# A change to a kernel

A Trainium2 kernel in raw Bass for eight cores. Each change is traced through the code before it is run; then its result is given, and at the end why.

## The inputs

From the reference program:

~~~python
kernel_name = 'mk_sandwich_d2_jaxref_1024_06e271'
~~~

The reference program's inputs, by name, type and shape, before any split over the cores:

~~~text
L0_attn_x: float32 [8, 2048, 1024]
L0_attn_W_qkv: float32 [1024, 3072]
L0_attn_b_qkv: float32 [3072]
L0_attn_W_vconv: float32 [1024, 3]
L0_ffn_W1: float32 [4096, 1024]
L0_ffn_b1: float32 [4096]
L0_ffn_W2: float32 [1024, 4096]
L0_ffn_b2: float32 [1024]
L1_attn_basis: float32 [1024, 256]
L1_attn_q_coeffs: float32 [256, 256]
L1_attn_k_coeffs: float32 [256, 256]
L1_attn_v_coeffs: float32 [256, 256]
L1_attn_o_coeffs: float32 [256, 256]
L1_attn_decay_logit: float32 []
L1_attn_out_scale: float32 []
L1_ffn_ln1_w: float32 [1024]
L1_ffn_ln1_b: float32 [1024]
L1_ffn_ln2_w: float32 [1024]
L1_ffn_ln2_b: float32 [1024]
L1_ffn_smha_sim: float32 [1024, 8]
L1_ffn_smha_gates: float32 [8]
L1_ffn_q_proj: float32 [8, 1024, 128]
L1_ffn_k_proj: float32 [8, 1024, 128]
L1_ffn_v_proj: float32 [8, 1024, 128]
L1_ffn_o_proj: float32 [8, 128, 1024]
L1_ffn_moe_sim: float32 [1024, 8]
L1_ffn_moe_gates: float32 [8]
L1_ffn_w1: float32 [8, 1024, 1024]
L1_ffn_w2: float32 [8, 1024, 1024]
~~~

## The kernel

This version passes the check below. Parts that the changes do not touch are left out, as marked.

~~~python
import numpy as np
from contextlib import ExitStack
import concourse.bass as bass
import concourse.mybir as mybir
from concourse.bass_utils import run_bass_kernel_spmd
F32 = mybir.dt.float32
BF16 = mybir.dt.bfloat16
AF = mybir.ActivationFunctionType
ALU = mybir.AluOpType
AX = mybir.AxisListType
T = 2048
D = 1024
NT = T // 128
ND = D // 128
EPS = 1e-5
REG1 = 40960
REG2 = 73728
REG3 = 106496
REG4 = 139264
REG5 = 172032
WS = 204800
INPUT_SPECS = [
# ... lines 23 to 53 left out
    def __init__(self, eng, sem):
        self.eng = eng
        self.sem = sem
        self.n = 0
    def link(self, ins):
        self.n += 1
        ins.then_inc(self.sem, 1)
        self.eng.wait_ge(self.sem, self.n)
def build():
    nc = bass.Bass("TRN2", target_bir_lowering=False)
    inp = {}
    for name, shape in INPUT_SPECS:
        inp[name] = nc.dram_tensor(name, shape, F32, kind="ExternalInput").ap()
    out = nc.dram_tensor("out", [T, D], F32, kind="ExternalOutput").ap()
    w1t_sc = nc.dram_tensor("w1t_sc", [4 * D, D], BF16, kind="Internal").ap()
    w2t_sc = nc.dram_tensor("w2t_sc", [D, 4 * D], BF16, kind="Internal").ap()
    x1_sc = nc.dram_tensor("x1_sc", [T, D], F32, kind="Internal").ap()
    x4_sc = nc.dram_tensor("x4_sc", [T, D], F32, kind="Internal").ap()
    def sem(name):
        return nc.alloc_semaphore(name)
    def sb(name, shape, dtype):
        return nc.alloc_sbuf_tensor(name, shape, dtype)
    def at(name, shape, dtype, offset):
        return nc.alloc_sbuf_tensor_at(name, shape, dtype, offset=offset)
    def ps(scope, name, shape, dtype):
        return scope.enter_context(nc.psum_tensor(name, shape, dtype))
    idbf = sb("idbf", [128, 128], BF16)
# ... lines 81 to 83 left out
    sm = sb("sm", [128, 16], F32)
    ssum = sb("ssum", [128, 2], F32)
    sq_scr = sb("sq_scr", [128, D], F32)
    bqkv_row = sb("bqkv_row", [1, 3 * D], BF16)
    wv_pp = sb("wv_pp", [128, 24], F32)
    asums = sb("asums", [128, 64], F32)
    taus = sb("taus", [128, 4], F32)
    tot_sb = sb("tot_sb", [1, 2], F32)
# ... lines 92 to 95 left out
    b1_pp = sb("b1_pp", [128, 32], F32)
# ... lines 97 to 104 left out
    sim_b = [sb("sim1_b", [128, 64], BF16), sb("sim2_b", [128, 64], BF16)]
# ... lines 106 to 114 left out
    idf32 = sb("idf32", [128, 128], F32)
# ... lines 116 to 119 left out
    a1ln = at("a1ln", [128, D], BF16, REG1 - 4096)
    tmd = at("tmd", [128, D], BF16, REG1 - 2048)
    b2_bc = at("b2_bc", [128, D], F32, REG1 - 4096)
    NSLOT, NSLOT1 = 6, 2
    tw = at("tw", [128, NSLOT * 1024], F32, REG1)
    tw1 = at("tw1", [128, NSLOT1 * 1024], F32, REG5)
    absd = at("absd", [128, 1024], BF16, REG5 + NSLOT1 * 4096)
    thr = at("thr", [128, 1024], F32, REG1 + 24576)
    wtb = [at("wtb%d" % k, [128, 1024], BF16, REG1 + 28672 + 2048 * k) for k in range(2)]
# ... lines 129 to 143 left out
    act_fm = at("act_fm", [128, ND * T], BF16, REG3)
    xt2 = at("xt2", [128, 2 * D], F32, WS)
    tmb = at("tmb", [128, D], BF16, WS + 16384)
    w1c = [at("w1c%d" % k, [128, 8 * 1024], BF16, (REG1, REG2)[k]) for k in range(2)]
    w2c = [at("w2c%d" % k, [128, 8 * 1024], BF16, (REG1, REG2)[k] + 16384) for k in range(2)]
    hf = [at("hf%d" % k, [128, 8 * 512], BF16, WS + 8192 * k) for k in range(2)]
    xr = [at("xr0", [128, D], F32, WS + 16384), sq_scr]
# ... lines 151 to 189 left out
        ps_b0 = ps(z, "ps_b0", [128, 4], F32)
# ... lines 191 to 198 left out
    with ExitStack() as z:
        ps_h = [ps(z, "ps_h%d" % k, [128, 1024], F32) for k in range(2)]
        ps_y = [ps(z, "ps_y%d" % k, [128, 512], F32) for k in range(4)]
# ... lines 202 to 227 left out
    s_fence = sem("fence")
# ... lines 229 to 231 left out
    s_abs = sem("abs_summed")
    s_t = [sem("p2_loaded%d" % k) for k in range(NSLOT)]
    s_wt = sem("ternary_made")
    s_ts = [sem("ternary_stored%d" % k) for k in range(2)]
    s_tsum, s_ttot, s_tscl, s_tbc = sem("tau_sums"), sem("tau_totals"), sem("tau_scaled"), sem("tau_bcast")
# ... lines 237 to 245 left out
        sem(n) for n in ("p_transposed", "p_evicted", "diag_made", "dw_made", "dw_transposed",
                         "dw_evicted", "av_psum", "av_evicted")]
    s_x2 = [sem("xt2_loaded%d" % k) for k in range(2)]
    s_x2add = sem("x2_added")
    s_rows, s_x1 = sem("ffn_biases"), sem("x1_stored")
    s_w1 = [sem("w1t_loaded%d" % k) for k in range(2)]
    s_w2 = [sem("w2t_loaded%d" % k) for k in range(2)]
    s_h, s_hev, s_y, s_yadd = sem("h_psum"), sem("h_gelu"), sem("y_psum"), sem("y_added")
    s_yst, s_yvar, s_yr, s_yb, s_xb, s_x2y = [
        sem(n) for n in ("y_half_stats", "y_var", "y_rstd", "y_shift", "x1_shifted", "x2_made")]
    s_xr = [sem("x1_loaded%d" % k) for k in range(2)]
    s_l1, s_sig, s_cl, s_lnd, s_cb2, s_bc = [
        sem(n) for n in ("l1_loaded", "sigmoids", "decay_clamped", "decay_log", "scal_psum", "scal_bcast")]
# ... lines 259 to 262 left out
        sem(n) for n in ("l1s_psum", "l1s_decayed", "l1s_transposed", "l1s_evicted", "l1r_psum",
                         "l1r_evicted", "l1o_psum", "l1o_evicted")]
    s_x4add, s_x4 = sem("x4_added"), sem("x4_stored")
    s_dcon, s_d0, s_nsq, s_npt, s_nmx, s_nr, s_nb, s_nbe, s_gb, s_d0d = [
        sem(n) for n in ("d_consts", "d_loaded", "sim_squares", "sim_norm_psum", "sim_norm_max", "sim_rnorm",
                         "sim_bcast_psum", "sim_bcast", "gate_bcast_psum", "gate_bcast")]
    s_gps, s_gev, s_gmx, s_grs, s_grelu, s_gexp2, s_grw, s_grt, s_grev = [
        sem(n) for n in ("gate_psum", "gate_evicted", "gate_max", "gate_rnorm", "gate_relu", "gate_exp",
                         "gate_rw", "gate_transposed", "gate_rw_evicted")]
    s_pq, s_bcp, s_bce, s_n1e, s_moa, s_moaev = [
        sem(n) for n in ("proj_loaded", "rw_bcast_psum", "rw_bcast", "n1e_made", "moa_psum", "moa_evicted")]
# ... lines 274 to 276 left out
        sem(n) for n in ("moe_i_psum", "moe_gelu", "moe_scaled", "moe_m_psum", "moe_added")]
# ... lines 278 to 288 left out
    b0_at = [[] for _ in range(NT)]
    todo = list(range(66))
    for i in range(NT):
        for _ in range(6 if i else 3):
            if todo:
                b0_at[i].append(todo.pop(0))
# ... lines 295 to 298 left out
    def outln_ap(i):
        return bass.AP(q_fm, 128 * i, [[ND * T, 128], [T, ND], [1, 128]])
    def sq_like(src):
        if len(src.ap) == 2:
            return sq_scr[:]
        return bass.AP(sq_scr, 0, [[D, 128], [128, ND], [1, 128]])
    def xrow(i):
        return X2[:, i * D:(i + 1) * D]
    def ln_stats_dve(v, ch, n, col, src, f=None):
        m, va, r = st(0, col), st(16, col), st(32, col)
        ax = AX.X if len(src.ap) == 2 else AX.XY
        ins = v.tensor_reduce(m, src, ax, ALU.add)
        if f is not None:
            ins = v.tensor_copy(st(48, col), f)
        ch.link(ins)
        v.wait_ge(s_sq, n + 1)
        v.tensor_reduce(va, sq_like(src), ax, ALU.add).then_inc(s_lnred, 1)
        v.wait_ge(s_lnred, n + 1)
        if f is not None:
            v.tensor_scalar(m, m, st(48, col), 1.0 / D, ALU.mult, ALU.mult)
            ch.link(v.tensor_mul(r, st(48, col), st(48, col)))
            ch.link(v.tensor_scalar(va, va, r, 1.0 / D, ALU.mult, ALU.mult))
        else:
            ch.link(v.tensor_scalar_mul(m, m, 1.0 / D))
            ch.link(v.tensor_scalar_mul(va, va, 1.0 / D))
        ch.link(v.tensor_mul(r, m, m))
        v.tensor_sub(va, va, r).then_inc(s_stat, 1)
    def ln_square_pool(g, n, src):
        if n > 0:
            g.wait_ge(s_lnred, n)
        g.tensor_tensor(sq_like(src), src, src, ALU.mult).then_inc(s_sq, 1)
    def rstd_act(s, ch, stats, c0, c1):
        s.wait_ge(s_stat, stats)
        ch.link(s.activation(lnst[:, 32 + c0:32 + c1], lnst[:, 16 + c0:16 + c1], AF.Ln, bias=eps_t[:, 0:1]))
        s.activation(lnst[:, 32 + c0:32 + c1], lnst[:, 32 + c0:32 + c1], AF.Exp, scale=-0.5).then_inc(s_rstd, 1)
    def st(base, col):
        return lnst[:, base + col:base + col + 1]
    def ln_apply_dve(v, ch, col, src, dst, scaled=False):
        m, r = st(0, col), st(32, col)
        ch.link(v.scalar_tensor_tensor(m, m, -1.0, r, ALU.mult, ALU.mult))
        if scaled:
            ch.link(v.tensor_mul(r, r, st(48, col)))
        return v.tensor_scalar(dst, src, r, m, ALU.mult, ALU.add)
    def transposes_pe(t, n, src, ps_t):
        t.wait_ge(s_app, n + 1)
        if n > 0:
            t.wait_ge(s_trev, n)
        for c in range(ND):
            ins = t.transpose(ps_t[:, c * 128:(c + 1) * 128], src[:, c * 128:(c + 1) * 128], idbf[:])
        ins.then_inc(s_tr, 1)
    def transposes_evict_dve(v, n, i, ps_t, dst):
        v.wait_ge(s_tr, n + 1)
        for c in range(ND):
            ins = v.tensor_copy(dst[:, c * T + i * 128:c * T + (i + 1) * 128], ps_t[:, c * 128:(c + 1) * 128])
        ins.then_inc(s_trev, 1)
    def ln_pass_dve(v, ch, ln0, rs, ap0, src_of, buf, ps_t, dst, with_stats=True):
        if with_stats:
            for i in range(NT):
                ln_stats_dve(v, ch, ln0 + i, i, src_of(i))
        v.wait_ge(s_rstd, rs + 1)
        for i in range(NT):
            if ap0 + i > 0:
                v.wait_ge(s_tr, ap0 + i)
            ln_apply_dve(v, ch, i, src_of(i), buf[:]).then_inc(s_app, 1)
            transposes_evict_dve(v, ap0 + i, i, ps_t, dst)
    def fence(eng, k):
        eng.drain().then_inc(s_fence, 1)
        eng.wait_ge(s_fence, 4 * k)
    def tensor_program(t):
# ... lines 368 to 403 left out
        def scores(i):
            W = 128 * (i + 1)
            for b in range(nblk[i]):
                w0, w1 = b * 512, min(W, b * 512 + 512)
                if i > 0 and b < nblk[i - 1]:
                    t.wait_ge(s_sev, cblk[i - 1] + b + 1)
                for kc in range(ND):
                    ins = t.matmul(ps_s[b][:, 0:w1 - w0], q_fm[:, kc * T + i * 128:kc * T + (i + 1) * 128],
                                   k_fm[:, kc * T + w0:kc * T + w1], start=(kc == 0), stop=(kc == ND - 1))
                ins.then_inc(s_sps, 1)
        scores(0)
        for i in range(NT):
            if i + 1 < NT:
                scores(i + 1)
            if i == 0:
# ... lines 419 to 421 left out
                t.wait_ge(s_tscl, 1)
                t.matmul(ps_b0[:, 2:4], ones_f[:], tot_sb[0:1, 0:2], start=True, stop=True).then_inc(s_tbc, 1)
            t.wait_ge(s_exp, i + 1)
            for bg in range(ngrp[i]):
# ... lines 426 to 451 left out
        for i in range(NT):
            transposes_pe(t, TR_B + i, tmb, ps_tr)
        fence(t, 5)
        def ffn_inner(n):
            c, g_ = n // 4, n % 4
            if g_ == 0:
                t.wait_ge(s_w1[c % 2], 128 * (c // 2 + 1))
            for ipr in range(4):
                k = 4 * n + ipr
                if k >= 2:
                    t.wait_ge(s_hev, 2 * (k - 1))
                for half in range(2):
                    ic = 2 * ipr + half
                    for dc in range(ND):
                        ins = t.matmul(ps_h[ipr % 2][:, half * 512:(half + 1) * 512],
                                       w1c[c % 2][:, dc * 1024 + ic * 128:dc * 1024 + (ic + 1) * 128],
                                       act_fm[:, dc * T + g_ * 512:dc * T + (g_ + 1) * 512],
                                       start=(dc == 0), stop=(dc == ND - 1))
                    ins.then_inc(s_h, 1)
        def ffn_outer(n):
            c, g_ = n // 4, n % 4
            if g_ == 0:
                t.wait_ge(s_w2[c % 2], 128 * (c // 2 + 1))
            t.wait_ge(s_hev, 8 * (n + 1))
            for u in range(4):
                for half in range(2):
                    k = 8 * n + 2 * u + half
                    if k >= 4:
                        t.wait_ge(s_yadd, k - 3)
                    for ic in range(ND):
                        ins = t.matmul(ps_y[k % 4][:], hf[n % 2][:, ic * 512 + u * 128:ic * 512 + (u + 1) * 128],
                                       w2c[c % 2][:, ic * 1024 + half * 512:ic * 1024 + (half + 1) * 512],
                                       start=(ic == 0), stop=(ic == ND - 1))
                    ins.then_inc(s_y, 1)
        ffn_inner(0)
        for n in range(1, 16):
            ffn_inner(n)
            ffn_outer(n - 1)
        ffn_outer(15)
        fence(t, 6)
        t.wait_ge(s_lnd, 1)
        t.matmul(ps_c0[:, 0:1], ones_f[:], scl[0:1, 3:4], start=True, stop=True)
        t.matmul(ps_c0[:, 1:2], ones_f[:], scl[0:1, 1:2], start=True, stop=True).then_inc(s_cb2, 1)
        t.wait_ge(s_l1, 144)
        for n in range(32):
# ... lines 497 to 501 left out
            else:
                x, c, h = (n - 16) // 4, (n - 16) // 2 % 2, n % 2
                src = cf_b[:, x * 512 + c * 256 + h * 128:x * 512 + c * 256 + (h + 1) * 128]
            t.transpose(ps_trC[:, 0:128], src, idbf[:]).then_inc(s_ctr, 1)
        t.wait_ge(s_ctev, 32)
        t.wait_ge(s_bc, 1)
# ... lines 508 to 631 left out
        for g_ in range(4):
# ... lines 633 to 653 left out
        for i in range(NT):
            W = 128 * (i + 1)
# ... lines 656 to 689 left out
        for g_ in range(4):
# ... lines 691 to 740 left out
    def vector_program(v):
        ch = Chain(v, s_dvc)
# ... lines 743 to 761 left out
        for c in range(ND):
# ... lines 763 to 766 left out
            v.scalar_tensor_tensor(cbuf[:, 0:T - 1], vc[:, 1:T], wv_pp[:, c * 3 + 2:c * 3 + 3],
                                   cbuf[:, 0:T - 1], ALU.mult, ALU.add).then_inc(s_cb, 1)
            for half in range(2):
                v.wait_ge(s_ct, 2 * c + half + 1)
# ... lines 771 to 776 left out
        for i in range(NT):
            W = 128 * (i + 1)
# ... lines 779 to 785 left out
            v.wait_ge(s_mask, i + 1)
            v.reduce_max(sm[:, 8:9], S_sb[:, 0:W], AX.X, negate=True).then_inc(s_max, 1)
            for k in b0_at[i]:
                if k == 0:
                    v.wait_ge(s_abs, 64)
                    v.tensor_reduce(sm[:, 9:10], asums[:, 0:32], AX.X, ALU.add)
                    v.tensor_reduce(sm[:, 10:11], asums[:, 32:64], AX.X, ALU.add).then_inc(s_tsum, 1)
                    v.wait_ge(s_ttot, 1)
                    ch.link(v.tensor_scalar_mul(tot_sb[0:1, 0:2], ps_b0[0:1, 0:2], 1.0 / (4096 * D)))
                    v.tensor_scalar(tot_sb[0:1, 0:2], tot_sb[0:1, 0:2], 1e-8, 0.5,
                                    ALU.max, ALU.mult).then_inc(s_tscl, 1)
                    v.wait_ge(s_tbc, 1)
                    v.tensor_copy(taus[:, 0:1], ps_b0[:, 2:3])
                    v.tensor_copy(taus[:, 2:3], ps_b0[:, 3:4])
                    v.tensor_scalar_mul(taus[:, 1:2], ps_b0[:, 2:3], -1.0)
                    ch.link(v.tensor_scalar_mul(taus[:, 3:4], ps_b0[:, 3:4], -1.0))
                elif k >= 2:
                    col = k - 2
                    m, slot = col // 32, col % NSLOT
                    twa = tw[:, slot * 1024:(slot + 1) * 1024]
                    v.wait_ge(s_t[slot], 16 * (col // NSLOT + 1))
                    if col > 0:
                        v.wait_ge(s_wt, col)
                    ch.link(v.tensor_scalar(thr[:], twa, taus[:, 2 * m + 1:2 * m + 2], 1.0, ALU.is_ge, ALU.subtract))
                    if col >= 2:
                        v.wait_ge(s_ts[col % 2], 16 * (col // 2))
                    v.scalar_tensor_tensor(wtb[col % 2][:], twa, taus[:, 2 * m:2 * m + 1], thr[:],
                                           ALU.is_gt, ALU.add).then_inc(s_wt, 1)
# ... lines 814 to 841 left out
        for i in range(NT):
            xa = xt2[:, (i % 2) * D:(i % 2 + 1) * D]
            v.wait_ge(s_x2[i % 2], 16 * (i // 2 + 1))
            v.tensor_add(xrow(i), xa, outln_ap(i)).then_inc(s_x2add, 1)
            v.wait_ge(s_x2add, i + 1)
            ln_stats_dve(v, ch, LN_B + i, i, xrow(i))
        ln_pass_dve(v, ch, LN_B, RS_B, AP_B, xrow, tmb, ps_tr, act_fm, with_stats=False)
        fence(v, 5)
        def y_shift(i):
            o = i % 2
            v.wait_ge(s_yr, i + 1)
            v.scalar_tensor_tensor(brs[:, 3 * o + 2:3 * o + 3], bmv[:, 2 * o:2 * o + 1], -1.0,
                                   brs[:, 3 * o + 1:3 * o + 2], ALU.mult, ALU.mult).then_inc(s_yb, 1)
        def x2_make(i):
            o = i % 2
            v.wait_ge(s_xb, i + 1)
            v.scalar_tensor_tensor(xrow(i), xrow(i), brs[:, 3 * o + 1:3 * o + 2], xr[o][:],
                                   ALU.mult, ALU.add).then_inc(s_x2y, 1)
        v.wait_ge(s_rows, 32)
        v.wait_ge(s_x1, 256)
        for n in range(16):
            c, g_ = n // 4, n % 4
            for u in range(4):
                i = g_ * 4 + u
                o = i % 2
                for half in range(2):
                    k = 8 * n + 2 * u + half
                    dd = X2[:, i * D + half * 512:i * D + (half + 1) * 512]
                    v.wait_ge(s_y, k + 1)
                    if c == 0:
                        v.tensor_add(dd, ps_y[k % 4][:], b2_bc[:, half * 512:(half + 1) * 512]).then_inc(s_yadd, 1)
                    else:
                        v.wait_ge(s_yadd, k - 31)
                        v.tensor_add(dd, dd, ps_y[k % 4][:]).then_inc(s_yadd, 1)
                if c == 3:
                    v.wait_ge(s_yadd, 8 * n + 2 * u + 2)
                    if i >= 2:
                        v.wait_ge(s_x2y, i - 1)
# ... lines 880 to 997 left out
        def affine(wcol):
            v.wait_ge(s_trev, 16 * (4 if wcol == 0 else 5))
            for c in range(ND):
                ch.link(v.tensor_scalar(act_fm[:, c * T:(c + 1) * T], act_fm[:, c * T:(c + 1) * T],
                                        lnw_pp[:, wcol * 8 + c:wcol * 8 + c + 1],
                                        lnw_pp[:, (wcol + 1) * 8 + c:(wcol + 1) * 8 + c + 1], ALU.mult, ALU.add))
# ... lines 1004 to 1038 left out
        for g_ in range(4):
# ... lines 1040 to 1059 left out
        for i in range(NT):
            W = 128 * (i + 1)
# ... lines 1062 to 1084 left out
        for g_ in range(4):
# ... lines 1086 to 1139 left out
    def scalar_program(s):
        ch = Chain(s, s_acc)
        def abs_sum(k):
            slot = k % NSLOT1
            s.wait_ge(s_u[slot], 16 * (k // NSLOT1 + 1))
            if k > 0:
                s.wait_ge(s_abs, k)
            s.activation(absd[:], tw1[:, slot * 1024:(slot + 1) * 1024], AF.Abs,
                         accum_out=asums[:, k:k + 1]).then_inc(s_abs, 1)
        s.wait_ge(s_vconst, 1)
        for k in range(32):
# ... lines 1151 to 1157 left out
        for i in range(NT):
            W = 128 * (i + 1)
# ... lines 1160 to 1167 left out
        rstd_act(s, ch, 48, 0, 16)
        for i in range(NT):
            s.dma_start(out=x1_sc[i * 128:(i + 1) * 128, :], in_=xrow(i)).then_inc(s_x1, 16)
        fence(s, 5)
        s.wait_ge(s_rows, 32)
        def x1_shift(i):
            o = i % 2
            s.wait_ge(s_xr[o], 16 * (i // 2 + 1))
            s.wait_ge(s_yb, i + 1)
            s.activation(xr[o][:], xr[o][:], AF.Identity, bias=brs[:, 3 * o + 2:3 * o + 3]).then_inc(s_xb, 1)
        for n in range(16):
            c, g_ = n // 4, n % 4
            if n >= 2:
                s.wait_ge(s_y, 8 * (n - 1))
            for ic in range(8):
                s.wait_ge(s_h, 8 * n + ic + 1)
                s.activation(hf[n % 2][:, ic * 512:(ic + 1) * 512],
                             ps_h[ic // 2 % 2][:, (ic % 2) * 512:(ic % 2 + 1) * 512], AF.Gelu,
                             bias=b1_pp[:, c * 8 + ic:c * 8 + ic + 1]).then_inc(s_hev, 1)
                if n >= 14 and ic % 2 == 1:
                    x1_shift(4 * (n - 14) + ic // 2)
        for i in range(8, 16):
# ... lines 1190 to 1214 left out
        def gating_act(mi):
            s.wait_ge(s_gmx, mi + 1)
            ch.link(s.activation(glst[:], glst[:], AF.Ln))
            s.activation(glst[:], glst[:], AF.Exp, scale=-0.5).then_inc(s_grs, 1)
            for i in range(NT):
                s.wait_ge(s_grelu, 16 * mi + i + 1)
                s.activation(t8b[:], lgb[:], AF.Exp).then_inc(s_gexp2, 1)
# ... lines 1222 to 1226 left out
        for i in range(NT):
            W = 128 * (i + 1)
# ... lines 1229 to 1242 left out
        for e in range(8):
            for g_ in range(4):
                for ipr in range(4):
# ... lines 1246 to 1248 left out
                    s.activation(scaled[:, ipr * 1024:(ipr + 1) * 1024], ps_i5[ipr % 2][:],
                                 AF.Gelu).then_inc(s_mg, 1)
                    ni += 1
        fence(s, 21)
        rstd_act(s, ch, 144, 0, 16)
    def gpsimd_program(g):
        ch = Chain(g, s_poc)
        g.dma_start(out=bqkv_row[:], in_=inp["L0_attn_b_qkv"]).then_inc(s_pro, 16)
        g.dma_start(out=wv_pp[:].rearrange("p (c k) -> p c k", k=3),
                    in_=inp["L0_attn_W_vconv"].rearrange("(c p) k -> p c k", p=128)).then_inc(s_pro, 16)
        ch.link(g.iota(idbf[:], [[1, 128]], base=0, channel_multiplier=-1, allow_small_or_imprecise_dtypes=True))
        ch.link(g.tensor_single_scalar(idbf[:], idbf[:], 0.0, ALU.is_equal))
        g.tensor_scalar_mul(nidbf[:], idbf[:], -1.0).then_inc(s_gid, 1)
        ch.link(g.memset(mhalf[:], -0.5))
        g.dma_start(out=b1_pp[:], in_=inp["L0_ffn_b1"].rearrange("one (c p) -> p (one c)", p=128),
                    allow_slow_non_contiguous=True).then_inc(s_rows, 16)
        g.dma_start(out=b2_bc[:], in_=inp["L0_ffn_b2"].broadcast_to([128, D])).then_inc(s_rows, 16)
        g.dma_start(out=xstage[:].rearrange("p (i d) -> p i d", i=NT),
                    in_=inp["L0_attn_x"].rearrange("(i p) d -> p i d", p=128)).then_inc(s_xa, 16)
        g.wait_ge(s_xa, 16)
        for i in range(NT):
# ... lines 1270 to 1280 left out
        W1s = w1t_sc.rearrange("(c p) d -> p c d", p=128)
        W2s = w2t_sc.rearrange("(c p) d -> p c d", p=128)
        for i in range(NT):
# ... lines 1284 to 1287 left out
            for k in b0_at[i]:
                if k >= 2:
                    col = k - 2
                    if col < 32:
                        dst = W1s[:, col:col + 1, :]
                    else:
                        c, h = (col - 32) // 4, (col - 32) % 4
                        dst = W2s[:, c:c + 1, h * 1024:(h + 1) * 1024]
                    g.wait_ge(s_wt, col + 1)
                    g.dma_start(out=dst, in_=wtb[col % 2][:].rearrange("p (c d) -> p c d", c=1)
                                ).then_inc(s_ts[col % 2], 16)
# ... lines 1299 to 1301 left out
        for i in range(NT):
            g.wait_ge(s_x2add, i + 1)
            ln_square_pool(g, LN_B + i, xrow(i))
        fence(g, 5)
        for i in range(NT):
# ... lines 1307 to 1311 left out
        fence(g, 6)
        g.dma_start(out=scl[0:1, 0:1], in_=inp["L1_attn_decay_logit"]).then_inc(s_l1, 16)
        g.dma_start(out=scl[0:1, 1:2], in_=inp["L1_attn_out_scale"]).then_inc(s_l1, 16)
        g.dma_start(out=g8s[0:1, 0:8], in_=inp["L1_ffn_smha_gates"]).then_inc(s_l1, 16)
        g.dma_start(out=g8s[0:1, 8:16], in_=inp["L1_ffn_moe_gates"]).then_inc(s_l1, 16)
        g.dma_start(out=basis_b[:].rearrange("p (c b) -> p c b", c=8),
                    in_=inp["L1_attn_basis"].rearrange("(c p) b -> p c b", p=128)).then_inc(s_l1, 16)
        for x, name in enumerate("qkvo"):
            g.dma_start(out=cf_b[:, x * 512:(x + 1) * 512].rearrange("p (c b) -> p c b", c=2),
                        in_=inp["L1_attn_%s_coeffs" % name].rearrange("(c p) b -> p c b", p=128)).then_inc(s_l1, 16)
        g.wait_ge(s_cwev, 26)
        g.iota(dio[:], [[1, 4096]], base=-1920, channel_multiplier=-1,
               allow_small_or_imprecise_dtypes=True).then_inc(s_gio, 1)
        fence(g, 7)
        for i in range(NT):
# ... lines 1327 to 1384 left out
    def sync_program(q):
        W1r = inp["L0_ffn_W1"].rearrange("(c p) d -> p c d", p=128)
        W2r = inp["L0_ffn_W2"].rearrange("(c p) d -> p c d", p=128)
        def wsrc(b):
            if b < 32:
                return W1r[:, b:b + 1, :]
            c, h = (b - 32) // 4, (b - 32) % 4
            return W2r[:, c:c + 1, h * 1024:(h + 1) * 1024]
        for k in range(64):
            slot = k % NSLOT1
            if k >= NSLOT1:
                q.wait_ge(s_abs, k - NSLOT1 + 1)
            q.dma_start(out=tw1[:, slot * 1024:(slot + 1) * 1024].rearrange("p (c d) -> p c d", c=1),
                        in_=wsrc(k)).then_inc(s_u[slot], 16)
        q.wait_ge(s_qev, 96)
        for k in range(64):
            slot = k % NSLOT
            if k >= NSLOT:
                q.wait_ge(s_wt, k - NSLOT + 1)
            q.dma_start(out=tw[:, slot * 1024:(slot + 1) * 1024].rearrange("p (c d) -> p c d", c=1),
                        in_=wsrc(k)).then_inc(s_t[slot], 16)
        q.wait_ge(s_fence, 16)
        for i in range(NT):
            if i >= 2:
                q.wait_ge(s_x2add, i - 1)
            q.dma_start(out=xt2[:, (i % 2) * D:(i % 2 + 1) * D],
                        in_=inp["L0_attn_x"][i * 128:(i + 1) * 128, :]).then_inc(s_x2[i % 2], 16)
        q.wait_ge(s_ts[0], 512)
        q.wait_ge(s_ts[1], 512)
        for c in range(4):
            if c == 1:
                q.wait_ge(s_fence, 20)
            if c >= 2:
                q.wait_ge(s_h, 32 * (c - 1))
            for dc in range(8):
                q.dma_start(out=w1c[c % 2][:, dc * 1024:(dc + 1) * 1024],
                            in_=w1t_sc[c * 1024:(c + 1) * 1024, dc * 128:(dc + 1) * 128],
                            transpose=True).then_inc(s_w1[c % 2], 16)
            if c >= 2:
                q.wait_ge(s_y, 32 * (c - 1))
            for ic in range(8):
                q.dma_start(out=w2c[c % 2][:, ic * 1024:(ic + 1) * 1024],
                            in_=w2t_sc[:, c * 1024 + ic * 128:c * 1024 + (ic + 1) * 128],
                            transpose=True).then_inc(s_w2[c % 2], 16)
        q.wait_ge(s_x1, 256)
        for i in range(NT):
            if i >= 2:
                q.wait_ge(s_x2y, i - 1)
            q.dma_start(out=xr[i % 2][:], in_=x1_sc[i * 128:(i + 1) * 128, :]).then_inc(s_xr[i % 2], 16)
        for i in range(NT):
            q.wait_ge(s_x4add, i + 1)
            q.dma_start(out=x4_sc[i * 128:(i + 1) * 128, :], in_=xrow(i)).then_inc(s_x4, 16)
        q.wait_ge(s_x4, 256)
        q.wait_ge(s_fence, 84)
        for i in range(NT):
            if i >= 2:
# ... lines 1441 to 1459 left out
def shard_inputs(inputs, core):
    m = {}
    for name, shape in INPUT_SPECS:
        v = np.asarray(inputs[name])
        if name == "L0_attn_x":
            v = np.ascontiguousarray(v[core])
        m[name] = np.ascontiguousarray(
            v.astype(np.float32, copy=False).reshape(shape))
    return m
def kernel(**inputs):
    nc = build()
    in_maps = [shard_inputs(inputs, c) for c in range(8)]
    res = run_bass_kernel_spmd(nc, in_maps, core_ids=list(range(8)))
    return np.stack([res.results[c]["out"] for c in range(8)], axis=0)
~~~

## The check

Each version is built for the chip and then run in the instruction-level simulator with its race detector on. The run must end, and the outputs must be finite and agree with the reference within bounds. A version can fail by a data race, a semaphore race, a deadlock, NaN or inf, wrong values, a read of memory that it has not written, or a refusal by the build. The simulator fills memory that was never written with NaN and refuses most reads of bytes that still belong to an earlier tile.

## Change 1, to the kernel above

~~~diff
--- before.py
+++ after.py
@@ -65,8 +65,6 @@
     for name, shape in INPUT_SPECS:
         inp[name] = nc.dram_tensor(name, shape, F32, kind="ExternalInput").ap()
     out = nc.dram_tensor("out", [T, D], F32, kind="ExternalOutput").ap()
-    w1t_sc = nc.dram_tensor("w1t_sc", [4 * D, D], BF16, kind="Internal").ap()
-    w2t_sc = nc.dram_tensor("w2t_sc", [D, 4 * D], BF16, kind="Internal").ap()
     x1_sc = nc.dram_tensor("x1_sc", [T, D], F32, kind="Internal").ap()
     x4_sc = nc.dram_tensor("x4_sc", [T, D], F32, kind="Internal").ap()
     def sem(name):
@@ -102,6 +100,7 @@
     g8s = sb("g8s", [1, 16], F32)
     lnd_pp = sb("lnd_pp", [128, 1], F32)
     osc_pp = sb("osc_pp", [128, 1], F32)
+    a1ln = sb("a1ln", [128, D], BF16)
     sim_b = [sb("sim1_b", [128, 64], BF16), sb("sim2_b", [128, 64], BF16)]
     simsq = sb("simsq", [128, 64], F32)
     rn_pp = sb("rn_pp", [128, 16], F32)
@@ -112,20 +111,18 @@
     t8b = sb("t8b", [128, 8], F32)
     mkb_ = sb("mkb_", [128, 24], F32)
     rw_t = sb("rw_t", [128, 8], BF16)
+    tmd = sb("tmd", [128, D], BF16)
     idf32 = sb("idf32", [128, 128], F32)
     sel8 = sb("sel8", [8, 8 * 128], BF16)
     nrm8 = sb("nrm8", [1, 16], F32)
     lgall = sb("lgall", [128, 128], F32)
     glst = sb("glst", [128, 16], F32)
-    a1ln = at("a1ln", [128, D], BF16, REG1 - 4096)
-    tmd = at("tmd", [128, D], BF16, REG1 - 2048)
-    b2_bc = at("b2_bc", [128, D], F32, REG1 - 4096)
-    NSLOT, NSLOT1 = 6, 2
-    tw = at("tw", [128, NSLOT * 1024], F32, REG1)
+    NSLOT, NSLOT1 = 3, 2
+    tw = at("tw", [128, NSLOT * 1024], F32, REG1 + 16384)
     tw1 = at("tw1", [128, NSLOT1 * 1024], F32, REG5)
     absd = at("absd", [128, 1024], BF16, REG5 + NSLOT1 * 4096)
-    thr = at("thr", [128, 1024], F32, REG1 + 24576)
-    wtb = [at("wtb%d" % k, [128, 1024], BF16, REG1 + 28672 + 2048 * k) for k in range(2)]
+    thr = at("thr", [128, 1024], BF16, REG1 + 28672)
+    wtb = [at("wtb%d" % k, [128, 1024], BF16, (REG1 + 30720, WS + 22528)[k]) for k in range(2)]
     q_fm = at("q_fm", [128, ND * T], BF16, REG2)
     k_fm = at("k_fm", [128, ND * T], BF16, REG3)
     v_fm = at("v_fm", [128, ND * T], BF16, REG4)
@@ -144,10 +141,11 @@
     act_fm = at("act_fm", [128, ND * T], BF16, REG3)
     xt2 = at("xt2", [128, 2 * D], F32, WS)
     tmb = at("tmb", [128, D], BF16, WS + 16384)
-    w1c = [at("w1c%d" % k, [128, 8 * 1024], BF16, (REG1, REG2)[k]) for k in range(2)]
-    w2c = [at("w2c%d" % k, [128, 8 * 1024], BF16, (REG1, REG2)[k] + 16384) for k in range(2)]
-    hf = [at("hf%d" % k, [128, 8 * 512], BF16, WS + 8192 * k) for k in range(2)]
-    xr = [at("xr0", [128, D], F32, WS + 16384), sq_scr]
+    w1c = [at("w1c%d" % k, [128, 8 * 512], BF16, (REG1, REG2)[k]) for k in range(2)]
+    w2c = [at("w2c%d" % k, [128, 4 * 1024], BF16, (REG1, REG2)[k] + 8192) for k in range(2)]
+    hf = [at("hf%d" % k, [128, 4 * 512], BF16, REG2 + 16384 + 4096 * k) for k in range(2)]
+    xr = [at("xr%d" % k, [128, D], F32, REG2 + 24576 + 4096 * k) for k in range(2)]
+    b2_bc = at("b2_bc", [128, D], F32, WS + 18432)
     basis_b = at("basis_b", [128, 8 * 256], BF16, REG1)
     cf_b = at("cf_b", [128, 4 * 2 * 256], BF16, REG1 + 4096)
     basisT = at("basisT", [128, 2 * 1024], BF16, REG1 + 8192)
@@ -197,8 +195,9 @@
             ps_at = ps(y, "ps_at", [128, 1024], BF16)
             ps_o = ps(y, "ps_o", [128, 1024], F32)
     with ExitStack() as z:
-        ps_h = [ps(z, "ps_h%d" % k, [128, 1024], F32) for k in range(2)]
-        ps_y = [ps(z, "ps_y%d" % k, [128, 512], F32) for k in range(4)]
+        ps_h = [ps(z, "ps_h%d" % k, [128, 512], F32) for k in range(4)]
+        ps_y = [ps(z, "ps_y%d" % k, [128, 512], F32) for k in range(3)]
+        ps_w = ps(z, "ps_w", [128, 1024], BF16)
     with ExitStack() as z:
         ps_c0 = ps(z, "ps_c0", [128, 1024], F32)
         ps_c1 = ps(z, "ps_c1", [128, 1024], F32)
@@ -231,8 +230,7 @@
     s_u = [sem("p1_loaded%d" % k) for k in range(NSLOT1)]
     s_abs = sem("abs_summed")
     s_t = [sem("p2_loaded%d" % k) for k in range(NSLOT)]
-    s_wt = sem("ternary_made")
-    s_ts = [sem("ternary_stored%d" % k) for k in range(2)]
+    s_wt, s_wtr, s_wev = sem("ternary_made"), sem("ternary_transposed"), sem("ternary_evicted")
     s_tsum, s_ttot, s_tscl, s_tbc = sem("tau_sums"), sem("tau_totals"), sem("tau_scaled"), sem("tau_bcast")
     s_sq, s_lnred, s_lnsrc = sem("ln_squares"), sem("ln_reduced"), sem("ln_source")
     s_stat, s_rstd = sem("ln_stats_done"), sem("ln_rstd")
@@ -248,8 +246,6 @@
     s_x2 = [sem("xt2_loaded%d" % k) for k in range(2)]
     s_x2add = sem("x2_added")
     s_rows, s_x1 = sem("ffn_biases"), sem("x1_stored")
-    s_w1 = [sem("w1t_loaded%d" % k) for k in range(2)]
-    s_w2 = [sem("w2t_loaded%d" % k) for k in range(2)]
     s_h, s_hev, s_y, s_yadd = sem("h_psum"), sem("h_gelu"), sem("y_psum"), sem("y_added")
     s_yst, s_yvar, s_yr, s_yb, s_xb, s_x2y = [
         sem(n) for n in ("y_half_stats", "y_var", "y_rstd", "y_shift", "x1_shifted", "x2_made")]
@@ -286,12 +282,6 @@
     c1blk = [sum(n1blk[:i]) for i in range(NT + 1)]
     n1grp = [(16 - 4 * (i // 4) + 7) // 8 for i in range(NT)]
     c1grp = [sum(n1grp[:i]) for i in range(NT + 1)]
-    b0_at = [[] for _ in range(NT)]
-    todo = list(range(66))
-    for i in range(NT):
-        for _ in range(6 if i else 3):
-            if todo:
-                b0_at[i].append(todo.pop(0))
     LN_A, LN_O, LN_B, LN_C, LN_C4, LN_X4, LN_1, LN_2, LN_F = [16 * k for k in range(9)]
     RS_A, RS_O, RS_B, RS_C, RS_C4, RS_X4, RS_1, RS_2, RS_F = 0, 1, 2, 3, 4, 6, 7, 8, 9
     TR_A, TR_B, TR_C, TR_1, TR_2 = [16 * k for k in range(5)]
@@ -304,6 +294,15 @@
         return bass.AP(sq_scr, 0, [[D, 128], [128, ND], [1, 128]])
     def xrow(i):
         return X2[:, i * D:(i + 1) * D]
+    def wt_dst(j):
+        c, r = j // 8, j % 8
+        if r < 4:
+            return bass.AP(w1c[c % 2], r * 128, [[4096, 128], [512, 8], [1, 128]])
+        return bass.AP(w2c[c % 2], (r - 4) * 256, [[4096, 128], [128, 2], [1024, 4], [1, 128]])
+    def wt_src(j):
+        if j % 8 < 4:
+            return ps_w[:]
+        return bass.AP(ps_w, 0, [[1024, 128], [512, 2], [128, 4], [1, 128]])
     def ln_stats_dve(v, ch, n, col, src, f=None):
         m, va, r = st(0, col), st(16, col), st(32, col)
         ax = AX.X if len(src.ap) == 2 else AX.XY
@@ -449,45 +448,53 @@
                 ins = t.matmul(ps_o[:, hs], B_sb[:], D_sb[:, hs], start=False, stop=True)
             ins.then_inc(s_o, 1)
         fence(t, 4)
+        def wt_transposes(j):
+            t.wait_ge(s_wt, j + 1)
+            if j > 0:
+                t.wait_ge(s_wev, j)
+            for b in range(8):
+                ins = t.transpose(ps_w[:, b * 128:(b + 1) * 128], wtb[j % 2][:, b * 128:(b + 1) * 128], idbf[:])
+            ins.then_inc(s_wtr, 1)
+        for j in range(8):
+            wt_transposes(j)
         for i in range(NT):
             transposes_pe(t, TR_B + i, tmb, ps_tr)
         fence(t, 5)
         def ffn_inner(n):
             c, g_ = n // 4, n % 4
             if g_ == 0:
-                t.wait_ge(s_w1[c % 2], 128 * (c // 2 + 1))
-            for ipr in range(4):
-                k = 4 * n + ipr
-                if k >= 2:
-                    t.wait_ge(s_hev, 2 * (k - 1))
-                for half in range(2):
-                    ic = 2 * ipr + half
-                    for dc in range(ND):
-                        ins = t.matmul(ps_h[ipr % 2][:, half * 512:(half + 1) * 512],
-                                       w1c[c % 2][:, dc * 1024 + ic * 128:dc * 1024 + (ic + 1) * 128],
-                                       act_fm[:, dc * T + g_ * 512:dc * T + (g_ + 1) * 512],
-                                       start=(dc == 0), stop=(dc == ND - 1))
-                    ins.then_inc(s_h, 1)
+                t.wait_ge(s_wev, 8 * c + 4)
+            for ic in range(4):
+                k = 4 * n + ic
+                if k >= 4:
+                    t.wait_ge(s_hev, k - 3)
+                for dc in range(ND):
+                    ins = t.matmul(ps_h[ic][:], w1c[c % 2][:, dc * 512 + ic * 128:dc * 512 + (ic + 1) * 128],
+                                   act_fm[:, dc * T + g_ * 512:dc * T + (g_ + 1) * 512],
+                                   start=(dc == 0), stop=(dc == ND - 1))
+                ins.then_inc(s_h, 1)
         def ffn_outer(n):
             c, g_ = n // 4, n % 4
             if g_ == 0:
-                t.wait_ge(s_w2[c % 2], 128 * (c // 2 + 1))
-            t.wait_ge(s_hev, 8 * (n + 1))
+                t.wait_ge(s_wev, 8 * c + 8)
+            t.wait_ge(s_hev, 4 * (n + 1))
             for u in range(4):
                 for half in range(2):
                     k = 8 * n + 2 * u + half
-                    if k >= 4:
-                        t.wait_ge(s_yadd, k - 3)
-                    for ic in range(ND):
-                        ins = t.matmul(ps_y[k % 4][:], hf[n % 2][:, ic * 512 + u * 128:ic * 512 + (u + 1) * 128],
+                    if k >= 3:
+                        t.wait_ge(s_yadd, k - 2)
+                    for ic in range(4):
+                        ins = t.matmul(ps_y[k % 3][:], hf[n % 2][:, ic * 512 + u * 128:ic * 512 + (u + 1) * 128],
                                        w2c[c % 2][:, ic * 1024 + half * 512:ic * 1024 + (half + 1) * 512],
-                                       start=(ic == 0), stop=(ic == ND - 1))
+                                       start=(ic == 0), stop=(ic == 3))
                     ins.then_inc(s_y, 1)
+                if u % 2 == 1 and n < 28:
+                    wt_transposes(8 + 2 * n + u // 2)
         ffn_inner(0)
-        for n in range(1, 16):
+        for n in range(1, 32):
             ffn_inner(n)
             ffn_outer(n - 1)
-        ffn_outer(15)
+        ffn_outer(31)
         fence(t, 6)
         t.wait_ge(s_lnd, 1)
         t.matmul(ps_c0[:, 0:1], ones_f[:], scl[0:1, 3:4], start=True, stop=True)
@@ -785,32 +792,19 @@
             v.wait_ge(s_sev, cblk[i + 1])
             v.wait_ge(s_mask, i + 1)
             v.reduce_max(sm[:, 8:9], S_sb[:, 0:W], AX.X, negate=True).then_inc(s_max, 1)
-            for k in b0_at[i]:
-                if k == 0:
-                    v.wait_ge(s_abs, 64)
-                    v.tensor_reduce(sm[:, 9:10], asums[:, 0:32], AX.X, ALU.add)
-                    v.tensor_reduce(sm[:, 10:11], asums[:, 32:64], AX.X, ALU.add).then_inc(s_tsum, 1)
-                    v.wait_ge(s_ttot, 1)
-                    ch.link(v.tensor_scalar_mul(tot_sb[0:1, 0:2], ps_b0[0:1, 0:2], 1.0 / (4096 * D)))
-                    v.tensor_scalar(tot_sb[0:1, 0:2], tot_sb[0:1, 0:2], 1e-8, 0.5,
-                                    ALU.max, ALU.mult).then_inc(s_tscl, 1)
-                    v.wait_ge(s_tbc, 1)
-                    v.tensor_copy(taus[:, 0:1], ps_b0[:, 2:3])
-                    v.tensor_copy(taus[:, 2:3], ps_b0[:, 3:4])
-                    v.tensor_scalar_mul(taus[:, 1:2], ps_b0[:, 2:3], -1.0)
-                    ch.link(v.tensor_scalar_mul(taus[:, 3:4], ps_b0[:, 3:4], -1.0))
-                elif k >= 2:
-                    col = k - 2
-                    m, slot = col // 32, col % NSLOT
-                    twa = tw[:, slot * 1024:(slot + 1) * 1024]
-                    v.wait_ge(s_t[slot], 16 * (col // NSLOT + 1))
-                    if col > 0:
-                        v.wait_ge(s_wt, col)
-                    ch.link(v.tensor_scalar(thr[:], twa, taus[:, 2 * m + 1:2 * m + 2], 1.0, ALU.is_ge, ALU.subtract))
-                    if col >= 2:
-                        v.wait_ge(s_ts[col % 2], 16 * (col // 2))
-                    v.scalar_tensor_tensor(wtb[col % 2][:], twa, taus[:, 2 * m:2 * m + 1], thr[:],
-                                           ALU.is_gt, ALU.add).then_inc(s_wt, 1)
+            if i == 0:
+                v.wait_ge(s_abs, 64)
+                v.tensor_reduce(sm[:, 9:10], asums[:, 0:32], AX.X, ALU.add)
+                v.tensor_reduce(sm[:, 10:11], asums[:, 32:64], AX.X, ALU.add).then_inc(s_tsum, 1)
+                v.wait_ge(s_ttot, 1)
+                ch.link(v.tensor_scalar_mul(tot_sb[0:1, 0:2], ps_b0[0:1, 0:2], 1.0 / (4096 * D)))
+                v.tensor_scalar(tot_sb[0:1, 0:2], tot_sb[0:1, 0:2], 1e-8, 0.5,
+                                ALU.max, ALU.mult).then_inc(s_tscl, 1)
+                v.wait_ge(s_tbc, 1)
+                v.tensor_copy(taus[:, 0:1], ps_b0[:, 2:3])
+                v.tensor_copy(taus[:, 2:3], ps_b0[:, 3:4])
+                v.tensor_scalar_mul(taus[:, 1:2], ps_b0[:, 2:3], -1.0)
+                ch.link(v.tensor_scalar_mul(taus[:, 3:4], ps_b0[:, 3:4], -1.0))
             for bg in range(ngrp[i]):
                 j0, j1 = bg * 8, min(i + 1, bg * 8 + 8)
                 v.wait_ge(s_at, cgrp[i] + bg + 1)
@@ -839,6 +833,19 @@
         for i in range(NT):
             ln_apply_dve(v, ch, i, outln_ap(i), outln_ap(i), scaled=True)
         fence(v, 4)
+        def ternary(j):
+            m, slot = (0 if j % 8 < 4 else 1), j % NSLOT
+            twa = tw[:, slot * 1024:(slot + 1) * 1024]
+            v.wait_ge(s_t[slot], 16 * (j // NSLOT + 1))
+            if j > 0:
+                v.wait_ge(s_wt, j)
+            ch.link(v.tensor_scalar(thr[:], twa, taus[:, 2 * m + 1:2 * m + 2], 1.0, ALU.is_ge, ALU.subtract))
+            if j >= 2:
+                v.wait_ge(s_wtr, j - 1)
+            v.scalar_tensor_tensor(wtb[j % 2][:], twa, taus[:, 2 * m:2 * m + 1], thr[:],
+                                   ALU.is_gt, ALU.add).then_inc(s_wt, 1)
+        for j in range(8):
+            ternary(j)
         for i in range(NT):
             xa = xt2[:, (i % 2) * D:(i % 2 + 1) * D]
             v.wait_ge(s_x2[i % 2], 16 * (i // 2 + 1))
@@ -859,7 +866,7 @@
                                    ALU.mult, ALU.add).then_inc(s_x2y, 1)
         v.wait_ge(s_rows, 32)
         v.wait_ge(s_x1, 256)
-        for n in range(16):
+        for n in range(32):
             c, g_ = n // 4, n % 4
             for u in range(4):
                 i = g_ * 4 + u
@@ -869,11 +876,13 @@
                     dd = X2[:, i * D + half * 512:i * D + (half + 1) * 512]
                     v.wait_ge(s_y, k + 1)
                     if c == 0:
-                        v.tensor_add(dd, ps_y[k % 4][:], b2_bc[:, half * 512:(half + 1) * 512]).then_inc(s_yadd, 1)
+                        v.tensor_add(dd, ps_y[k % 3][:], b2_bc[:, half * 512:(half + 1) * 512]).then_inc(s_yadd, 1)
                     else:
                         v.wait_ge(s_yadd, k - 31)
-                        v.tensor_add(dd, dd, ps_y[k % 4][:]).then_inc(s_yadd, 1)
-                if c == 3:
+                        v.tensor_add(dd, dd, ps_y[k % 3][:]).then_inc(s_yadd, 1)
+                if u % 2 == 0 and n < 28:
+                    ternary(8 + 2 * n + u // 2)
+                if c == 7:
                     v.wait_ge(s_yadd, 8 * n + 2 * u + 2)
                     if i >= 2:
                         v.wait_ge(s_x2y, i - 1)
@@ -1165,6 +1174,11 @@
                          accum_out=ssum[:, 0:1]).then_inc(s_exp, 1)
         rstd_act(s, ch, 32, 0, 16)
         fence(s, 4)
+        def wt_evict(j):
+            s.wait_ge(s_wtr, j + 1)
+            s.activation(wt_dst(j), wt_src(j), AF.Identity).then_inc(s_wev, 1)
+        for j in range(8):
+            wt_evict(j)
         rstd_act(s, ch, 48, 0, 16)
         for i in range(NT):
             s.dma_start(out=x1_sc[i * 128:(i + 1) * 128, :], in_=xrow(i)).then_inc(s_x1, 16)
@@ -1175,17 +1189,19 @@
             s.wait_ge(s_xr[o], 16 * (i // 2 + 1))
             s.wait_ge(s_yb, i + 1)
             s.activation(xr[o][:], xr[o][:], AF.Identity, bias=brs[:, 3 * o + 2:3 * o + 3]).then_inc(s_xb, 1)
-        for n in range(16):
+        for n in range(32):
             c, g_ = n // 4, n % 4
             if n >= 2:
                 s.wait_ge(s_y, 8 * (n - 1))
-            for ic in range(8):
-                s.wait_ge(s_h, 8 * n + ic + 1)
-                s.activation(hf[n % 2][:, ic * 512:(ic + 1) * 512],
-                             ps_h[ic // 2 % 2][:, (ic % 2) * 512:(ic % 2 + 1) * 512], AF.Gelu,
-                             bias=b1_pp[:, c * 8 + ic:c * 8 + ic + 1]).then_inc(s_hev, 1)
-                if n >= 14 and ic % 2 == 1:
-                    x1_shift(4 * (n - 14) + ic // 2)
+            for ic in range(4):
+                s.wait_ge(s_h, 4 * n + ic + 1)
+                s.activation(hf[n % 2][:, ic * 512:(ic + 1) * 512], ps_h[ic][:], AF.Gelu,
+                             bias=b1_pp[:, c * 4 + ic:c * 4 + ic + 1]).then_inc(s_hev, 1)
+                if n >= 30:
+                    x1_shift(4 * (n - 30) + ic)
+            if 1 <= n <= 28:
+                wt_evict(8 + 2 * (n - 1))
+                wt_evict(9 + 2 * (n - 1))
         for i in range(8, 16):
             x1_shift(i)
         fence(s, 6)
@@ -1262,7 +1278,6 @@
         ch.link(g.memset(mhalf[:], -0.5))
         g.dma_start(out=b1_pp[:], in_=inp["L0_ffn_b1"].rearrange("one (c p) -> p (one c)", p=128),
                     allow_slow_non_contiguous=True).then_inc(s_rows, 16)
-        g.dma_start(out=b2_bc[:], in_=inp["L0_ffn_b2"].broadcast_to([128, D])).then_inc(s_rows, 16)
         g.dma_start(out=xstage[:].rearrange("p (i d) -> p i d", i=NT),
                     in_=inp["L0_attn_x"].rearrange("(i p) d -> p i d", p=128)).then_inc(s_xa, 16)
         g.wait_ge(s_xa, 16)
@@ -1278,30 +1293,25 @@
                         in_=Wq[:, :, grp * 512:(grp + 1) * 512]).then_inc(s_w[grp % 2], 16)
         fence(g, 2)
         fence(g, 3)
-        W1s = w1t_sc.rearrange("(c p) d -> p c d", p=128)
-        W2s = w2t_sc.rearrange("(c p) d -> p c d", p=128)
         for i in range(NT):
             g.wait_ge(s_sev, cblk[i + 1])
             blk = S_sb[:, i * 128:(i + 1) * 128]
             g.affine_select(blk, blk, [[-1, 128]], ALU.is_ge, -1e30, base=0,
                             channel_multiplier=1).then_inc(s_mask, 1)
-            for k in b0_at[i]:
-                if k >= 2:
-                    col = k - 2
-                    if col < 32:
-                        dst = W1s[:, col:col + 1, :]
-                    else:
-                        c, h = (col - 32) // 4, (col - 32) % 4
-                        dst = W2s[:, c:c + 1, h * 1024:(h + 1) * 1024]
-                    g.wait_ge(s_wt, col + 1)
-                    g.dma_start(out=dst, in_=wtb[col % 2][:].rearrange("p (c d) -> p c d", c=1)
-                                ).then_inc(s_ts[col % 2], 16)
             g.wait_ge(s_oev, i + 1)
             ln_square_pool(g, LN_O + i, outln_ap(i))
         fence(g, 4)
+        def x_load(i):
+            g.dma_start(out=xt2[:, (i % 2) * D:(i % 2 + 1) * D],
+                        in_=inp["L0_attn_x"][i * 128:(i + 1) * 128, :]).then_inc(s_x2[i % 2], 16)
+        x_load(0)
+        x_load(1)
         for i in range(NT):
             g.wait_ge(s_x2add, i + 1)
+            if i + 2 < NT:
+                x_load(i + 2)
             ln_square_pool(g, LN_B + i, xrow(i))
+        g.dma_start(out=b2_bc[:], in_=inp["L0_ffn_b2"].broadcast_to([128, D])).then_inc(s_rows, 16)
         fence(g, 5)
         for i in range(NT):
             o = i % 2
@@ -1397,35 +1407,20 @@
             q.dma_start(out=tw1[:, slot * 1024:(slot + 1) * 1024].rearrange("p (c d) -> p c d", c=1),
                         in_=wsrc(k)).then_inc(s_u[slot], 16)
         q.wait_ge(s_qev, 96)
-        for k in range(64):
-            slot = k % NSLOT
-            if k >= NSLOT:
-                q.wait_ge(s_wt, k - NSLOT + 1)
-            q.dma_start(out=tw[:, slot * 1024:(slot + 1) * 1024].rearrange("p (c d) -> p c d", c=1),
-                        in_=wsrc(k)).then_inc(s_t[slot], 16)
-        q.wait_ge(s_fence, 16)
-        for i in range(NT):
-            if i >= 2:
-                q.wait_ge(s_x2add, i - 1)
-            q.dma_start(out=xt2[:, (i % 2) * D:(i % 2 + 1) * D],
-                        in_=inp["L0_attn_x"][i * 128:(i + 1) * 128, :]).then_inc(s_x2[i % 2], 16)
-        q.wait_ge(s_ts[0], 512)
-        q.wait_ge(s_ts[1], 512)
-        for c in range(4):
-            if c == 1:
-                q.wait_ge(s_fence, 20)
-            if c >= 2:
-                q.wait_ge(s_h, 32 * (c - 1))
-            for dc in range(8):
-                q.dma_start(out=w1c[c % 2][:, dc * 1024:(dc + 1) * 1024],
-                            in_=w1t_sc[c * 1024:(c + 1) * 1024, dc * 128:(dc + 1) * 128],
-                            transpose=True).then_inc(s_w1[c % 2], 16)
-            if c >= 2:
-                q.wait_ge(s_y, 32 * (c - 1))
-            for ic in range(8):
-                q.dma_start(out=w2c[c % 2][:, ic * 1024:(ic + 1) * 1024],
-                            in_=w2t_sc[:, c * 1024 + ic * 128:c * 1024 + (ic + 1) * 128],
-                            transpose=True).then_inc(s_w2[c % 2], 16)
+        def wt_load(j):
+            c, r = j // 8, j % 8
+            dst = tw[:, (j % NSLOT) * 1024:(j % NSLOT + 1) * 1024]
+            if r < 4:
+                f = (4 * c + r) * 128
+                q.dma_start(out=dst, in_=inp["L0_ffn_W1"][f:f + 128, :]).then_inc(s_t[j % NSLOT], 16)
+            else:
+                q.dma_start(out=dst.rearrange("p (two f) -> p two f", two=2),
+                            in_=inp["L0_ffn_W2"][(r - 4) * 256:(r - 3) * 256, c * 512:(c + 1) * 512].rearrange(
+                                "(two p) f -> p two f", p=128)).then_inc(s_t[j % NSLOT], 16)
+        for j in range(64):
+            if j >= NSLOT:
+                q.wait_ge(s_wt, j - NSLOT + 1)
+            wt_load(j)
         q.wait_ge(s_x1, 256)
         for i in range(NT):
             if i >= 2:
~~~

### Trace

**Step 1, the hunks in order.**
- The DRAM scratch `w1t_sc` and `w2t_sc` go.
- `a1ln` and `tmd` move to `sb`. `tw` shrinks to 3 slots at REG1+16384; `thr` becomes BF16; `wtb[1]` moves to WS+22528.
- `w1c` and `w2c` halve. `hf` and `xr` move into REG2; `b2_bc` moves to WS+18432.
- PSUM: `ps_h` is 4 one-bank tiles, `ps_y` goes from 4 tiles to 3, and `ps_w` is new.
- Semaphores: `s_ts`, `s_w1`, `s_w2` go; `s_wtr`, `s_wev` come. `b0_at` goes; `wt_dst` and `wt_src` come.
- Tensor: `wt_transposes` is added, and the FFN has 32 steps of 4 inner blocks.
- Vector: `ternary` moves after fence 4 and into the FFN loop; the tail condition becomes `c == 7`.
- Scalar: `wt_evict` is added, with `x1_shift` at `n >= 30`.
- Pool: weight stores go, `x_load` comes, and the `b2_bc` load is later.
- Sync: `wt_load` replaces the loads and transposing DMAs.

**Step 2, addresses.** REG1 = 40960. `w1c[0]` takes 40960–49152, `w2c[0]` up to 57344, `tw` 57344–69632, `thr` up to 71680, `wtb[0]` up to 73728. In REG2, weights take 16384 bytes, `hf` 8192 and `xr` 8192, exactly 32768. At WS, `xt2` ends at +8192, `tmb` at +18432, `b2_bc` at +22528, and `wtb[1]` ends at 229376, which is 224 KiB, the active partition size in the Trainium skill's SBUF page. There is no overlap among these. Slot 2 of `tw` is now loaded after `q.wait_ge(s_qev, 96)` over what was `thr`. Whether a convolution buffer sits there is in left-out lines, so that stays open.

**Step 3, is REG2 free when written early?** `outln_ap` reads `q_fm` there. `xr` loads wait for `s_x1` 256; those stores follow `rstd_act(s, ch, 48, ...)`, which waits for all 48 statistics, and each LN_B statistic follows `v.wait_ge(s_x2add, i + 1)`. The reads are over. Evictions 0–7 target chunk 0 in REG1; eviction 8 into REG2 comes after fence 5.

**Step 4, the weight layout.** For r < 4, block b of `ps_w` holds W1 columns 128b, and `wt_dst` places it at b·512 + r·128, as `dc * 512 + ic * 128` reads it. For r ≥ 4, the load puts (two, f) in a row; blocks are two·4 + ic, and the 4-D patterns send them to `(r-4)*256 + two*128 + ic*1024`, which matches `w2c`. The flat `ps_w[:]` against a `[128, 8, 128]` destination has equal counts. Scalar may read bf16 PSUM and write SBUF. Bias column `c*4+ic` spans 0–31.

**Step 5, weight reuse and handshakes.** Load j waits for `s_wt` ≥ j−2, so ternary j−3 has finished with that slot. Ternary j waits for transposes j−2 before `wtb[j % 2]`. Transposes j wait for eviction j−1. Chunk 2's first eviction, j=16, runs at scalar n=5 after `s_h` 24, past inner 3, the last reader of chunk 0's `w1c`; j=20 runs at n=7 after `s_y` 48, past outer 3. The last is n=28, j=63. At the first FFN trip, ternary 8 follows adds 0 and 1, and transposes 8 follow y group 3, whose wait is `s_yadd` ≥ 1. No cycle arises here.

**Step 6, PSUM count.** 4 + 3 + 1 tiles of one bank make 8. `ps_h[ic]` at k waits for `s_hev` ≥ k−3, so block k−4 has been read. `ps_y[k % 3]` waits for `s_yadd` ≥ k−2, so block k−3 has been added. Reuse is safe as data. The suspicion is the timing in the tail: Tensor can now run only three half-blocks ahead of Vector, not four.

**Step 7, where Vector calls `x2_make`.** The calls are left out, but their place is bounded. In trip i the printed order is the two adds, then `v.wait_ge(s_x2y, i - 1)` for i ≥ 2. Only `x2_make`, on Vector itself, increments `s_x2y`. At i=2 the wait is for 1, so `x2_make(0)` must be issued earlier in Vector's program. Trip 2 prints nothing of the kind before that wait, so `x2_make(0)` belongs to trip 0 or 1. It waits for `s_xb` ≥ 1, which `x1_shift(0)` on Scalar supplies.

**Step 8, the old tail by hand.** The last chunk starts at n=12. Scalar reaches `x1_shift(0)` at n=14, after `s.wait_ge(s_y, 104)`, so all of `ffn_outer(12)` must finish, ending with k=103. That group waited for `s_yadd` ≥ k−3 = 100, meaning adds 0–99. Add 99 is 8·12+3, half 1 of i=1. Vector performs it at the head of trip 1, before that trip's `x2_make(0)`. So outer 12 finished, and the shift was reached. The margin was exact.

**Step 9, the new tail by hand.** The last chunk starts at n=28. Scalar reaches `x1_shift(0)` at n=30 under `4 * (n - 30) + ic`. First it executes `s.wait_ge(s_y, 8 * (n - 1))`, which is 232. Groups k=0..231 make that count, so `ffn_outer(28)` must finish k=231 (u=3, half 1).

Tensor at k=231 executes `t.wait_ge(s_yadd, k - 2)`, that is 229: adds 0–228. Add 228 is 8·28+4, so u=2, half 0, i=2. Vector performs it only after trip 1 has ended, hence after `x2_make(0)`.

The three waits are then:
- Vector, trip 1 or earlier: `v.wait_ge(s_xb, 1)`, needing `x1_shift(0)`.
- Scalar, n=30: `s.wait_ge(s_y, 232)`, needing group 231.
- Tensor, k=231: `t.wait_ge(s_yadd, 229)`, needing the add for i=2.

Can another path raise one of them? `x1_shift` is called on Scalar only in this loop at n ≥ 30 and after it for 8–15. `s_yadd` comes only from the two Vector adds, and `s_y` only from `ffn_outer`. Scalar's n=30 activations also need `s_h` 121, from inner 30, which Tensor issues after outer 28. The n=28 guards mean no ternary or transposes intervene in outer 28. Nothing breaks the cycle, and it does not depend on relative speed.

**Step 10, remaining places.** `x_load(i + 2)` follows `s_x2add` i+1, so its half of `xt2` has been read. `s_rows` 32 needs both bias loads, and `b2_bc` goes over bytes whose attention users ended at fence 4. Neither shows a fault.

**Step 11, weighing.** The open point in step 2 rests on unseen lines. The cycle of step 9 rests on printed waits plus a call position that the printed `s_x2y` wait forces. It is met on every schedule in the last FFN chunk. The forecast is that the run stops there with Tensor, Vector and Scalar waiting on one another.

Verdict before the run: it deadlocks (chance of passing: 5 in 100).

### Result

The version was refused by the build.

~~~text
AssertionError: SBUF tensor wtb1_48 [227328, 229376) overlaps the runtime-reserved last 8 bytes [229368, 229376) of each SBUF partition; it must end at or below offset 229368
  line 1465, in kernel: nc = build()
  line 125, in build: wtb = [at("wtb%d" % k, [128, 1024], BF16, (REG1 + 30720, WS + 22528)[k]) for k in range(2)]
  line 75, in at: return nc.alloc_sbuf_tensor_at(name, shape, dtype, offset=offset)
~~~

## Trying a fix

The message says `wtb1_48` spans 227328 to 229376, while the last 8 bytes of each partition, from 229368, are reserved. `WS + 22528` is 227328, and 1024 BF16 elements add 2048 bytes, so the changed `wtb` line oversteps by 8. A repair needs 2048 bytes free from fence 4 to the last transposes. WS+8192 starts where `xt2` ends, and `hf` has left it.

Step 9's cycle stands behind the refusal: `x1_shift(0)` must precede Scalar's wait for 232. The wait for 240 needs add 236, of i=6, hence likely `x2_make(4)`, so shift 4 must precede that one. Step 2's open slot 2 lies over what was `thr`, which was formerly written only inside attention; its load needs fence 3, count 12, in case a convolution buffer lies there.

~~~diff
--- before.py
+++ after.py
@@ -123,5 +123,5 @@
     absd = at("absd", [128, 1024], BF16, REG5 + NSLOT1 * 4096)
     thr = at("thr", [128, 1024], BF16, REG1 + 28672)
-    wtb = [at("wtb%d" % k, [128, 1024], BF16, (REG1 + 30720, WS + 22528)[k]) for k in range(2)]
+    wtb = [at("wtb%d" % k, [128, 1024], BF16, (REG1 + 30720, WS + 8192)[k]) for k in range(2)]
     q_fm = at("q_fm", [128, ND * T], BF16, REG2)
     k_fm = at("k_fm", [128, ND * T], BF16, REG3)
@@ -1192,4 +1192,6 @@
         for n in range(32):
             c, g_ = n // 4, n % 4
+            if n == 30:
+                x1_shift(0)
             if n >= 2:
                 s.wait_ge(s_y, 8 * (n - 1))
@@ -1199,9 +1201,9 @@
                              bias=b1_pp[:, c * 4 + ic:c * 4 + ic + 1]).then_inc(s_hev, 1)
                 if n >= 30:
-                    x1_shift(4 * (n - 30) + ic)
+                    x1_shift(4 * (n - 30) + ic + 1)
             if 1 <= n <= 28:
                 wt_evict(8 + 2 * (n - 1))
                 wt_evict(9 + 2 * (n - 1))
-        for i in range(8, 16):
+        for i in range(9, 16):
             x1_shift(i)
         fence(s, 6)
@@ -1418,4 +1420,5 @@
                             in_=inp["L0_ffn_W2"][(r - 4) * 256:(r - 3) * 256, c * 512:(c + 1) * 512].rearrange(
                                 "(two p) f -> p two f", p=128)).then_inc(s_t[j % NSLOT], 16)
+        q.wait_ge(s_fence, 12)
         for j in range(64):
             if j >= NSLOT:
~~~

`wtb[1]` now ends at 215040, clear of `xt2`, `tmb` and `b2_bc`. Shift 0 needs at most groups up to 227, and shift 4 groups up to 235, none of which waits for a later activation, so both Scalar waits can be met. Each shift still runs once. The remaining risks are the unseen place of `y_shift`, and `ps_w` sharing a bank with `ps_tr` between fences 4 and 5, which no printed line excludes. A pass is more likely than not. Chance of passing: 66 in 100.

The patched version passed the check.

The run confirms that the build accepts the new `wtb[1]` address and that the run ends with agreeing outputs; it was not run on a chip. The patch cures the address fault. The printed lines do not show every tile placed by offset, so that no other live tile uses the 2048 bytes at `WS + 8192` rests on the passing run. No run tested the moved shifts or the fence wait alone. `q.wait_ge(s_fence, 12)` rests on a guess at left-out lines: it may add more order than needed, and it gives up loading the first three `tw` slots before fence 3.

## Why change 1 failed

The rule that decides comes from the message: a tile must end below the reserved bytes at the top of each partition, which lie inside the 224 KiB that the Trainium skill's SBUF page calls active. Before the change `wtb[1]` ended at 73728, inside REG1, and the highest end printed in the WS region was 225280, that of `xr0`. The assertion comes from the call in `at`, before any engine program is built.

On a chip. The build refuses this version, so no program exists and nothing reaches a chip.

The trace in hindsight. Step 2 went wrong. It reached the right end address, "`wtb[1]` ends at 229376", then took equality with the active size as a fit. Nothing checked whether the top bytes are free to the kernel, though the page cited also lists a reserve for descriptor scratch.

The cycle of steps 7 to 9 was never run: the build refused the failing version before it, and the patched version no longer has it. So it could not be the first failure, and step 11 and the verdict forecast the wrong one. Its counts hold on recount: `s_y` 232, group 231, `s_yadd` 229. It rests on the forced place of `x2_make(0)`, whose call is left out.

The patched version issues shift 0 before Scalar's wait for 232 and shift 4 before its wait for 240. Its pass fits the analysis but does not prove that the cycle was real, since no run had the new address with the old shifts.

To carry over. When a change places a tile at a fixed address near the top of the partition, compute its end and compare it with 229368, not with the 224 KiB partition size of 229376: the builder keeps the last 8 bytes, so any end above 229368 is refused.
